# A change to a kernel

A Trainium2 kernel in Tile for eight cores. Each change is traced through the code before it is run; then its result is given, and at the end why.

## The inputs

From the reference program:

~~~python
kernel_name = 'mk_decoder_postln_d1_seqx_r4_5dc5e0'
~~~

The reference program's inputs, by name, type and shape, before any split over the cores:

~~~text
x: bfloat16 [4, 512, 256]
ctx_512: bfloat16 [4, 512, 128]
L0_attn_emb_weight: bfloat16 [32, 16]
L0_attn_qkv_w: bfloat16 [3072, 256]
L0_attn_o_w: bfloat16 [256, 1024]
L0_xattn_Wk: bfloat16 [256, 256]
L0_xattn_bk: bfloat16 [256]
L0_xattn_Wq: bfloat16 [256, 256]
L0_xattn_bq: bfloat16 [256]
L0_xattn_Wv: bfloat16 [256, 256]
L0_xattn_bv: bfloat16 [256]
L0_xattn_Wck: bfloat16 [128, 256]
L0_xattn_bck: bfloat16 [256]
L0_xattn_Wcq: bfloat16 [256, 256]
L0_xattn_bcq: bfloat16 [256]
L0_xattn_Wcv: bfloat16 [128, 256]
L0_xattn_bcv: bfloat16 [256]
L0_xattn_Wp: bfloat16 [256, 256]
L0_xattn_bp: bfloat16 [256]
L0_ffn_W1: bfloat16 [256, 64]
L0_ffn_b1: bfloat16 [64]
L0_ffn_W2: bfloat16 [64, 8]
L0_ffn_b2: bfloat16 [8]
L0_ffn_Wa: bfloat16 [8, 256, 1024]
L0_ffn_Wb: bfloat16 [8, 1024, 256]
~~~

## The kernel

This version passes the check below.

~~~python
import numpy as np
from concourse import mybir, bass
from concourse.masks import make_identity
from concourse.replica_groups import get_hbm_peer
FP = mybir.dt.float32
BF = mybir.dt.bfloat16
U32 = mybir.dt.uint32
AF = mybir.ActivationFunctionType
ALU = mybir.AluOpType
AX = mybir.AxisListType
EPS = 1e-5
FIRST = [0, 1, 2, 3, 4, 5, 6, 7, 8, 12, 16, 23, 32, 46, 64, 91]
def input_shard_spec():
    return {}
def bucket_onehot():
    oh = np.zeros((32, 768), np.float32)
    for u in range(768):
        rel = 511 - u
        d = sum(1 for f in FIRST if f <= abs(rel)) - 1
        oh[(16 if rel > 0 else 0) + d, u] = 1.0
    import ml_dtypes
    return oh.astype(ml_dtypes.bfloat16).view(np.uint16).view(np.float32)
def kernel(tc, ins, outs):
    nc = tc.nc
    out = outs[0]
    W = {k[3:] if k.startswith("L0_") else k: v for k, v in ins.items()}
    PE, DVE, ACT, POOL, SP = nc.tensor, nc.vector, nc.scalar, nc.gpsimd, nc.sync
    with tc.sbuf_pool(name="c", bufs=1) as cp, tc.sbuf_pool(name="w", bufs=4) as wp, tc.sbuf_pool(name="P", bufs=6) as pP, \
            tc.psum_pool(name="pS", bufs=2) as pS, tc.psum_pool(name="pO", bufs=2) as pO, \
            tc.psum_pool(name="pM", bufs=2) as pM, tc.manual_schedule():
        def T(shape, dt, name, tag=None):
            return cp.tile(shape, dt, name=name, tag=tag or name)
        def psM(shape, dt=FP):
            return pM.tile(shape, dt, name="m", tag="m")
        ohp = T([32, 384], FP, "ohp")
        oh_dram = nc.inline_tensor(bucket_onehot(), name="oh_dram")
        POOL.dma_start(out=ohp[:], in_=oh_dram[:, :])
        ohb = ohp[:].bitcast(BF)
        emb16 = T([32, 16], BF, "emb16")
        POOL.dma_start(out=emb16[:], in_=W["attn_emb_weight"][:, :])
        spid = SP.partition_id()
        b, hf = spid // 2, spid % 2
        apid = ACT.partition_id()
        ahf = apid % 2
        wnat = []
        for sec in range(3):
            t = T([128, 4, 256], BF, f"wnat{sec}")
            ACT.dma_start(out=t[:], in_=W["attn_qkv_w"][bass.ds(ahf * 512 + sec * 1024, 512)].rearrange("(t p) f -> p t f", p=128))
            wnat.append(t)
        xsb = T([128, 4, 256], BF, "xsb")
        SP.dma_start(out=xsb[:], in_=W["x"][bass.ds(b, 1)].rearrange("o (t p) f -> p (o t) f", p=128))
        ohb = ohp[:].bitcast(BF)
        junk = T([128, 512], BF, "junk")
        DVE.memset(junk[:], 0.0)
        dpid = DVE.partition_id()
        dhf = dpid % 2
        emb = T([32, 8], BF, "emb")
        DVE.tensor_copy(emb[:], emb16[:, bass.ds(dhf * 8, 8)])
        jp = psM([128, 512])
        def warm(n):
            for _ in range(n):
                PE.matmul(jp[:], junk[:, 0:128], junk[:], start=True, stop=True)
        warm(8)
        ident = T([128, 128], BF, "ident")
        make_identity(nc, ident[:])
        dcol = T([32, 128], BF, "dcol")
        POOL.tensor_tensor(dcol[:], ohb[:, 0:1].broadcast_to([32, 128]), ohb[:, 767:768].broadcast_to([32, 128]), ALU.subtract)
        V1 = T([128, 4, 8, 65], BF, "V1")
        POOL.memset(V1[:, :, :, 64:65], 1.0)
        ones_r = T([1, 512], BF, "ones_r")
        POOL.memset(ones_r[:], 1.0)
        ident2 = T([128, 128], BF, "ident2")
        ones_f = T([1, 128], FP, "ones_f")
        mcol = T([128, 1], BF, "mcol")
        epsc = T([128, 2], FP, "epsc")
        mhalf = T([128, 2], FP, "mhalf")
        tri = T([128, 128], BF, "tri")
        def late_consts():
            POOL.memset(epsc[:], EPS)
            POOL.memset(mhalf[:], -0.5)
            POOL.memset(mcol[:], 1.0 / 512)
            POOL.memset(ones_f[:], 1.0)
            POOL.memset(tri[:], 1.0)
            POOL.affine_select(out=tri[:], in_=tri[:], pattern=[[1, 128]], compare_op=ALU.is_ge, fill=0.0, base=0, channel_multiplier=-1)
            POOL.tensor_scalar(ident2[:], ident[:], 2.0, None, ALU.mult)
        xT = T([128, 2, 512], BF, "xT")
        def evac(eng, dst, src):
            if eng is ACT:
                ACT.copy(dst, src)
            else:
                DVE.tensor_copy(dst, src)
        def transposes(blocks):
            pt = psM([128, len(blocks) * 128], BF)
            for i, blk in enumerate(blocks):
                PE.transpose(pt[:, 128 * i:128 * i + 128], blk, ident[:])
            return pt
        def transpose_into(dst, blocks, eng):
            pt = transposes(blocks)
            evac(eng, dst, pt[:])
        wT = [T([128, 2, 512], BF, f"wT{sec}") for sec in range(3)]
        def wtrans(sec, eng):
            transpose_into(wT[sec][:].rearrange("p a b -> p (a b)"), [wnat[sec][:, i, c * 128:c * 128 + 128] for c in range(2) for i in range(4)], eng)
        QT = [T([128, 512], BF, f"QT{p}") for p in range(4)]
        KT = [T([128, 512], BF, f"KT{p}") for p in range(4)]
        def proj_one(dst, w, p, eng):
            pt = psM([128, 512])
            for c in range(2):
                PE.matmul(pt[:], w[:, c, p * 128:p * 128 + 128], xT[:, c, :], start=c == 0, stop=c == 1)
            evac(eng, dst[:], pt[:])
        def proj_q(p, eng=DVE):
            proj_one(QT[p], wT[0], p, eng)
        def proj_k(p, eng=DVE):
            proj_one(KT[p], wT[1], p, eng)
        def proj_v(t, eng=DVE):
            pt = psM([128, 512])
            for c in range(2):
                PE.matmul(pt[:], xT[:, c, t * 128:t * 128 + 128], wT[2][:, c, :], start=c == 0, stop=c == 1)
            evac(eng, V1[:, t, :, 0:64], pt[:].rearrange("p (h d) -> p h d", d=64))
        st = pS.tile([128, 2, 512], FP, name="S", tag="S")
        for i in range(2):
            PE.matmul(st[0:8, i, 0:384], emb[:], ohb[:, 384 * i:384 * i + 384], start=True, stop=True)
        PE.matmul(st[:, 0, 384:392], dcol[:], emb[:], start=True, stop=True)
        nfar = T([8, 1], FP, "nfar")
        DVE.tensor_scalar(nfar[:], st[0:8, 1, 383:384], -1.0, None, ALU.mult)
        tbl = T([8, 2, 384], BF, "tbl")
        ACT.activation(tbl[:], st[0:8, :, 0:384], AF.Exp, bias=nfar[:])
        cfar = T([128, 2, 8], FP, "cfar")
        for i in range(2):
            ACT.activation(cfar[:, i, :], st[:, 0, 384:392], AF.Exp, scale=1.0 - 2 * i)
        E = T([128, 8, 640], BF, "E")
        tflat = tbl[:].rearrange("p a b -> p (a b)")
        for h in range(8):
            sl = tflat[h:h + 1, 127:767]
            SP.dma_start(out=E[:, h, :], in_=bass.AP(sl.tensor, sl.offset, [list(sl.ap[0]), [-1, 128], [1, 640]]))
        transpose_into(xT[:].rearrange("p a b -> p (a b)"), [xsb[:, t, c * 128:c * 128 + 128] for c in range(2) for t in range(4)], DVE)
        warm(2)
        wtrans(0, DVE)
        warm(1)
        proj_q(0, ACT)
        wtrans(1, DVE)
        warm(2)
        proj_k(0, DVE)
        wtrans(2, ACT)
        V1c = T([128, 2, 8, 65], BF, "V1c")
        E2 = T([128, 8, 96], BF, "E2")
        def far_right(p):
            for h in (2 * p, 2 * p + 1):
                POOL.tensor_scalar(V1c[:, :, h, :], V1[:, 2:4, h, :], cfar[:, 0, h:h + 1], None, ALU.mult)
                POOL.tensor_scalar(E2[:, h, :], E[:, h, 288:384], cfar[:, 1, h:h + 1], None, ALU.mult)
        ctxn = T([128, 4, 128], BF, "ctxn")
        SP.dma_start(out=ctxn[:], in_=W["ctx_512"][bass.ds(b, 1)].rearrange("o (t p) f -> p (o t) f", p=128))
        xw = {}
        for n in ("Wck", "Wcv"):
            xw[n] = T([128, 1, 144], BF, n)
            POOL.memset(xw[n][:, :, 128:144], 0.0)
            SP.dma_start(out=xw[n][:, 0, 0:128], in_=W["xattn_" + n][:, bass.ds(hf * 128, 128)])
        for n in ("Wq", "Wk", "Wv", "Wcq"):
            xw[n] = T([128, 2, 144], BF, n)
            POOL.memset(xw[n][:, :, 128:144], 0.0)
            SP.dma_start(out=xw[n][:, :, 0:128], in_=W["xattn_" + n][:, bass.ds(hf * 128, 128)].rearrange("(t p) f -> p t f", p=128))
        brow = T([1, 4, 144], BF, "brow")
        POOL.memset(brow[:, :, 128:144], 0.0)
        for i, n in enumerate(("bq", "bk", "bcq", "bck")):
            SP.dma_start(out=brow[0:1, i, 0:128], in_=W["xattn_" + n][bass.ds(hf * 128, 128)].rearrange("(o f) -> o f", o=1))
        bvr = T([1, 2, 256], BF, "bvr")
        for i, n in enumerate(("bv", "bcv")):
            SP.dma_start(out=bvr[0:1, i, :], in_=W["xattn_" + n][:].rearrange("(o f) -> o f", o=1))
        ow = T([128, 2, 2, 512], BF, "ow")
        for i in range(2):
            half = hf if i == 0 else 1 - hf
            SP.dma_start(out=ow[:, i, :, :], in_=W["attn_o_w"][:, bass.ds(half * 512, 512)].rearrange("(t p) f -> p t f", p=128))
        wpn = T([128, 2, 256], BF, "wpn")
        SP.dma_start(out=wpn[:], in_=W["xattn_Wp"][:, :].rearrange("(t p) f -> p t f", p=128))
        wpj = T([128, 2, 256], BF, "wpj")
        for i in range(2):
            half = hf if i == 0 else 1 - hf
            SP.dma_start(out=wpj[:, i, :], in_=W["xattn_Wp"][bass.ds(half * 128, 128)])
        bp = T([1, 256], BF, "bp")
        SP.dma_start(out=bp[:], in_=W["xattn_bp"][:].rearrange("(o f) -> o f", o=1))
        w1b = T([128, 2, 64], BF, "w1b")
        SP.dma_start(out=w1b[:], in_=W["ffn_W1"][:, :].rearrange("(t p) f -> p t f", p=128))
        w2b = T([64, 8], BF, "w2b")
        SP.dma_start(out=w2b[:], in_=W["ffn_W2"][:, :])
        b12 = T([1, 72], BF, "b12")
        SP.dma_start(out=b12[:, 0:64], in_=W["ffn_b1"][:].rearrange("(o f) -> o f", o=1))
        SP.dma_start(out=b12[:, 64:72], in_=W["ffn_b2"][:].rearrange("(o f) -> o f", o=1))
        def slots(ap, h):
            return bass.AP(ap.tensor, ap.offset, [list(ap.ap[0]), [16, h], [1, 32]])
        xp = {n: T([128, xw[n].shape[1], 8, 32], BF, n + "p") for n in ("Wck", "Wcq", "Wk", "Wq")}
        bpd = T([1, 4, 8, 32], BF, "bpd")
        w1f = T([128, 2, 64], FP, "w1f")
        w2f = T([64, 8], FP, "w2f")
        b12f = T([1, 72], FP, "b12f")
        def pad_bias():
            for i in range(4):
                POOL.tensor_copy(bpd[:, i], slots(brow[0:1, i, :], 8))
        def pad_w(n):
            for c in range(xw[n].shape[1]):
                POOL.tensor_copy(xp[n][:, c], slots(xw[n][:, c, :], 8))
        def pad_weights():
            POOL.tensor_copy(w1f[:], w1b[:])
            POOL.tensor_copy(w2f[:], w2b[:])
            POOL.tensor_copy(b12f[:], b12[:])
        wa = T([128, 8, 2, 1024], BF, "wa")
        wb = T([128, 8, 8, 256], BF, "wb")
        pieces = []
        for z in range(8):
            for c in range(2):
                pieces.append((wa[:, z, c], W["ffn_Wa"][z, 128 * c:128 * c + 128]))
            for c in range(2):
                pieces.append((wb[:, z, 4 * c:4 * c + 4], W["ffn_Wb"][z, 512 * c:512 * c + 512].rearrange("(t p) f -> p t f", p=128)))
        sync_dep = mybir.DependencyInfo(mybir.DependencyClass.Sync, mybir.DependencyReason.DATA)
        def load_piece(after):
            if pieces:
                d, src = pieces.pop(0)
                i = SP.dma_start(out=d, in_=src)
                tc.add_manual_dep(i.ins, after.ins.name, sync_dep, reason="pace")
        rec = T([128, 96], FP, "rec")
        aT = [[[T([128, 2, 256], BF, f"aT{o}{q}{g}") for g in range(2)] for q in range(2)] for o in range(2)]
        yT = [[T([128, 256], BF, f"yT{o}{q}") for q in range(2)] for o in range(2)]
        omine = T([128, 2, 256], BF, "omine")
        oall = T([128, 8, 2, 256], BF, "oall")
        okm = T([128, 2], BF, "okm")
        okall = T([128, 8, 2], BF, "okall")
        shared = [t[:] for q in range(2) for t in aT[1][q]] + [t[:] for t in yT[1]] + [oall[:], okall[:]]
        x1 = T([128, 4, 256], BF, "x1", "wnat0")
        x1T = T([128, 2, 512], BF, "x1T", "wnat1")
        x2 = T([128, 4, 256], BF, "x2")
        x2T = T([128, 2, 512], BF, "x2T", "wnat2")
        owT = T([128, 8, 256], BF, "owT")
        with tc.collective(replica_groups=[list(range(8))], shared_outs=shared, sems=8) as cc:
            def psend(dst, src, sem):
                for arm in tc.SwitchCoreId([mybir.EngineType.Pool], n=128):
                    info = get_hbm_peer(arm.pa)
                    cc.remote_dma(dst, src, remote_sem=sem, pid=info.peer_pid, routing_id=info.peer_routing_id, dma_engine_mask=info.peer_dma_mask)
                cc.wait_inc(sem, 16, acquire=[dst])
            class Tile1:
                def __init__(self, qh, p, j):
                    self.qh, self.p, self.j = qh, p, j
                    self.plain = p == 0
                def S(self):
                    qh, p, j = self.qh, self.p, self.j
                    self.s = pS.tile([128, 2, 512], FP, name="S", tag="S")
                    for s in range(2):
                        kt = 2 * j + 1 - s
                        for i in range(2):
                            PE.matmul(self.s[:, i, 256 * s:256 * s + 256], KT[p][64 * i:64 * i + 64, kt * 128:kt * 128 + 128],
                                      QT[p][64 * i:64 * i + 64, qh * 256:qh * 256 + 256], start=True, stop=True)
                def X(self):
                    self.P = pP.tile([128, 2, 512], BF, name="P", tag="P")
                    return ACT.activation(self.P[:], self.s[:], AF.Exp, scale=0.125)
                def M(self):
                    qh, p, j, P = self.qh, self.p, self.j, self.P
                    c0 = qh * 256 - 128 * (2 * j + 1) + 384
                    if qh == 1 and j == 0:
                        v = P[:, :, 0:96]
                        DVE.tensor_tensor(v, v, E[:, 2 * p:2 * p + 2, c0:c0 + 96], ALU.mult)
                    elif qh == 0 and j == 1 and not self.plain:
                        v = P[:, :, 416:512]
                        DVE.tensor_tensor(v, v, E2[:, 2 * p:2 * p + 2, :], ALU.mult)
                    else:
                        e = E[:, 2 * p:2 * p + 2, c0:c0 + 256]
                        e = bass.AP(e.tensor, e.offset, [list(e.ap[0]), list(e.ap[1]), [128, 2], [1, 256]])
                        v = P[:].rearrange("p i (s f) -> p i s f", s=2)
                        DVE.tensor_tensor(v, v, e, ALU.mult)
                def PV(self):
                    qh, p, j, P = self.qh, self.p, self.j, self.P
                    if j == 0:
                        po_l1[0] = pO.tile([128, 2, 2, 65], FP, name="O", tag="O")
                    po = po_l1[0]
                    for s in range(2):
                        kt = 2 * j + 1 - s
                        v = V1c[:, kt - 2] if qh == 0 and j == 1 and not self.plain else V1[:, kt]
                        for i in range(2):
                            for qt in range(2):
                                PE.matmul(po[:, qt, i, :], P[:, i, 256 * s + 128 * qt:256 * s + 128 * qt + 128], v[:, 2 * p + i, :],
                                          start=(j == 0 and s == 0 and i == 0 and qt == 0), stop=(j == 1 and s == 1 and i == 1 and qt == 1), skip_group_check=True)
                def end0(self):
                    if self.j == 0:
                        return
                    po = po_l1[0]
                    o = (self.qh * 4 + self.p) * 4
                    rv = rec[:, o:o + 4].rearrange("p (t i) -> p t i", t=2)
                    DVE.reciprocal(rv, po[:, :, :, 64])
                    self.a = wp.tile([128, 2, 2, 64], BF, name="a", tag="a")
                    DVE.tensor_tensor(self.a[:], po[:, :, :, 0:64], rv.unsqueeze(3).broadcast_to([128, 2, 2, 64]), ALU.mult)
                def end1(self):
                    if self.j == 0:
                        return
                    qh, p = self.qh, self.p
                    pt = transposes([self.a[:, t].rearrange("p i d -> p (i d)") for t in range(2)])
                    DVE.tensor_copy(aT[0][qh][p // 2][:, p % 2, :], pt[:])
                    if p % 2:
                        g = p // 2
                        psend(aT[1][qh][g][:], aT[0][qh][g][:], cc.sems[qh * 2 + g])
            po_l1 = [None]
            def ln_a(po):
                stt = wp.tile([128, 2, 6], FP, name="bs", tag="bs")
                mv = wp.tile([128, 2, 2], FP, name="mv", tag="mv")
                rs = wp.tile([128, 2], FP, name="rs", tag="rs")
                for t in range(2):
                    DVE.bn_stats(stt[:, t, :], po[:, t, :])
                for t in range(2):
                    DVE.bn_aggr(mv[:, t, :], stt[:, t, :])
                POOL.tensor_tensor(rs[:], mv[:, :, 1], epsc[:], ALU.add)
                POOL.tensor_tensor(rs[:], rs[:], mhalf[:], ALU.pow)
                return po, mv, rs
            def ln_b(st, dst):
                po, mv, rs = st
                for t in range(2):
                    DVE.tensor_scalar(dst[:, t, :], po[:, t, :], mv[:, t, 0:1], rs[:, t:t + 1], ALU.subtract, ALU.mult)
            def to_T(src, dst, qh):
                pt = transposes([src[:, 2 * qh + t, c * 128:c * 128 + 128] for c in range(2) for t in range(2)])
                DVE.tensor_copy(dst[:, :, qh * 256:qh * 256 + 256], pt[:].rearrange("p (c t) -> p c t", c=2))
            held = {}
            def l1_out_a(qh):
                po = psM([128, 2, 256])
                for t in range(2):
                    PE.matmul(po[:, t, :], ident[:], xsb[:, 2 * qh + t, :], start=t == 0, stop=False, skip_group_check=True)
                for o in range(2):
                    for f in range(4):
                        for t in range(2):
                            PE.matmul(po[:, t, :], aT[o][qh][f // 2][:, f % 2, t * 128:t * 128 + 128], owT[:, o * 4 + f, :],
                                      start=False, stop=(o == 1 and f == 3 and t == 1), skip_group_check=True)
                held[1, qh] = ln_a(po)
            def l1_out_b(qh):
                ln_b(held[1, qh], x1[:, 2 * qh:2 * qh + 2, :])
            def owt(half, eng=DVE):
                transpose_into(owT[:, 4 * half:4 * half + 4, :].rearrange("p a b -> p (a b)"),
                               [ow[:, half, c, i * 128:i * 128 + 128] for i in range(4) for c in range(2)], eng)
            ctxT = T([128, 512], BF, "ctxT")
            QT2 = [T([128, 2, 256], BF, f"QT2{q}") for q in range(2)]
            KT2 = [T([128, 2, 256], BF, f"KT2{q}") for q in range(2)]
            QC2 = [T([128, 2, 256], BF, f"QC2{q}") for q in range(2)]
            KC2 = T([128, 2, 512], BF, "KC2")
            V2 = T([128, 4, 8, 17], BF, "V2")
            VC2 = T([128, 4, 8, 17], BF, "VC2")
            POOL.memset(V2[:, :, :, 16:17], 1.0)
            POOL.memset(VC2[:, :, :, 16:17], 1.0)
            bcol = T([128, 8], FP, "bcol")
            crow = T([1, 256], BF, "crow")
            def ctx_t():
                transpose_into(ctxT[:], [ctxn[:, t, :] for t in range(4)], DVE)
            bvc = T([128, 2], BF, "bvc")
            def ctx_bias():
                pt = psM([128, 512])
                for i, n in enumerate(("Wq", "Wk", "Wcq", "Wck")):
                    for g in range(2):
                        PE.matmul(pt[:, 2 * i + g:2 * i + g + 1], bpd[0:1, i, 4 * g:4 * g + 4, :].rearrange("p h d -> p (h d)"), ones_r[:, 0:1], start=True, stop=True)
                for c in range(2):
                    for i in range(2):
                        PE.matmul(pt[:, 8 + c:9 + c], bvr[0:1, i, 128 * c:128 * c + 128], ones_r[:, 0:1], start=i == 0, stop=i == 1)
                DVE.tensor_copy(bcol[:], pt[:, 0:8])
                DVE.tensor_copy(bvc[:], pt[:, 8:10])
            def ctx_crow():
                pc = psM([128, 512])
                for c in range(2):
                    PE.matmul(pc[0:1, 0:256], bvc[:, c:c + 1], wpn[:, c, :], start=c == 0, stop=False)
                PE.matmul(pc[0:1, 0:256], ones_r[:, 0:1], bp[:], start=False, stop=True)
                DVE.tensor_copy(crow[:], pc[0:1, 0:256])
            def ctx_k(g):
                pt = psM([128, 512])
                PE.matmul(pt[:], xp["Wck"][:, 0, 4 * g:4 * g + 4, :].rearrange("p h d -> p (h d)"), ctxT[:], start=True, stop=True)
                DVE.tensor_scalar(KC2[:, g, :], pt[:], bcol[:, 6 + g:7 + g], None, ALU.add)
            def ctx_v():
                pt = psM([128, 4, 128])
                for t in range(4):
                    PE.matmul(pt[:, t, :], ctxT[:, t * 128:t * 128 + 128], xw["Wcv"][:, 0, 0:128], start=True, stop=True)
                DVE.tensor_copy(VC2[:, :, :, 0:16], pt[:].rearrange("p t (h d) -> p t h d", d=16))
            def proj2(qh, n):
                q0 = qh * 256
                bi, dst = {"Wcq": (2, QC2), "Wq": (0, QT2), "Wk": (1, KT2)}[n]
                pt = psM([128, 2, 256])
                for g in range(2):
                    for c in range(2):
                        PE.matmul(pt[:, g, :], xp[n][:, c, 4 * g:4 * g + 4, :].rearrange("p h d -> p (h d)"), x1T[:, c, q0:q0 + 256], start=c == 0, stop=c == 1)
                for g in range(2):
                    DVE.tensor_scalar(dst[qh][:, g, :], pt[:, g, :], bcol[:, 2 * bi + g:2 * bi + g + 1], None, ALU.add)
            def proj2_v(qh):
                q0 = qh * 256
                pt = psM([128, 2, 128])
                for t in range(2):
                    for c in range(2):
                        PE.matmul(pt[:, t, :], x1T[:, c, q0 + t * 128:q0 + t * 128 + 128], xw["Wv"][:, c, 0:128], start=c == 0, stop=c == 1)
                DVE.tensor_copy(V2[:, 2 * qh:2 * qh + 2, :, 0:16], pt[:].rearrange("p t (h d) -> p t h d", d=16))
            po_l2 = [None]
            ysb = [wp.tile([128, 2, 2, 4, 16], BF, name="ysb", tag="ysb") for _ in range(2)]
            class Tile2:
                def __init__(self, qh, g, hp, kind, blocks, masked, first, last):
                    self.qh, self.g, self.hp, self.kind, self.blocks, self.masked, self.first, self.last = qh, g, hp, kind, blocks, masked, first, last
                def S(self):
                    qh, g = self.qh, self.g
                    self.s = pS.tile([128, 2, 512], FP, name="S", tag="S")
                    PE.matmul(self.s[:, 0, 0:384], junk[:, 0:128], junk[:, 0:384], start=True, stop=True)
                    for (kt, ql, qu, c0) in self.blocks:
                        for i in range(2):
                            hs = (2 * self.hp + i) * 32
                            if self.kind == "s":
                                lh = KT2[kt // 2][hs:hs + 16, g, (kt % 2) * 128:(kt % 2) * 128 + 128]
                                rh = QT2[qh][hs:hs + 16, g, ql:qu]
                            else:
                                lh = KC2[hs:hs + 16, g, kt * 128:kt * 128 + 128]
                                rh = QC2[qh][hs:hs + 16, g, ql:qu]
                            PE.matmul(self.s[:, i, c0:c0 + qu - ql], lh, rh, start=True, stop=True)
                def X(self):
                    b = self.blocks[-1]
                    n = b[3] + b[2] - b[1]
                    self.P = pP.tile([128, 2, 512], BF, name="P", tag="P")
                    return ACT.activation(self.P[:, :, 0:n], self.s[:, :, 0:n], AF.Exp, scale=0.25)
                def M(self):
                    if self.masked:
                        v = self.P[:].rearrange("p i (s f) -> p i s f", s=2)[:, :, :, 0:128]
                        DVE.tensor_tensor(v, v, tri[:].unsqueeze(1).unsqueeze(1).broadcast_to([128, 2, 2, 128]), ALU.mult)
                def PV(self):
                    if self.first:
                        po_l2[0] = pO.tile([128, 2, 4, 2, 17], FP, name="O", tag="O")
                    po = po_l2[0]
                    n = 0
                    last_kt = self.blocks[-1][0]
                    for (kt, ql, qu, c0) in self.blocks:
                        for i in range(2):
                            h = 4 * self.g + 2 * self.hp + i
                            for qt in range(ql // 128, qu // 128):
                                c = c0 + qt * 128 - ql
                                PE.matmul(po[:, qt, 2 * self.hp + i, 0 if self.kind == "s" else 1, :], self.P[:, i, c:c + 128],
                                          (V2 if self.kind == "s" else VC2)[:, kt, h, :], start=self.first and n == 0,
                                          stop=self.last and kt == last_kt and i == 1, skip_group_check=True)
                                n += 1
                def end0(self):
                    if not self.last:
                        return
                    po = po_l2[0]
                    o = 32 + (self.qh * 2 + self.g) * 16
                    rv = rec[:, o:o + 16].rearrange("p (a b c) -> p a b c", a=2, b=4)
                    DVE.reciprocal(rv, po[:, :, :, :, 16])
                    yy = wp.tile([128, 2, 4, 2, 16], BF, name="yy", tag="yy")
                    DVE.tensor_tensor(yy[:], po[:, :, :, :, 0:16], rv.unsqueeze(4).broadcast_to([128, 2, 4, 2, 16]), ALU.mult)
                    DVE.tensor_tensor(ysb[self.qh][:, :, self.g], yy[:, :, :, 0], yy[:, :, :, 1], ALU.add)
                def end1(self):
                    if not self.last or self.g == 0:
                        return
                    qh = self.qh
                    pt = transposes([ysb[qh][:, t].rearrange("p g h d -> p (g h d)") for t in range(2)])
                    DVE.tensor_copy(yT[0][qh][:], pt[:])
                    psend(yT[1][qh][:], yT[0][qh][:], cc.sems[4 + qh])
            def l2_out_a(qh):
                po = psM([128, 2, 256])
                for t in range(2):
                    PE.matmul(po[:, t, :], ident[:], x1[:, 2 * qh + t, :], start=t == 0, stop=False, skip_group_check=True)
                    PE.matmul(po[:, t, :], ones_r[:, 0:128], crow[:], start=False, stop=False, skip_group_check=True)
                for o in range(2):
                    for t in range(2):
                        PE.matmul(po[:, t, :], yT[o][qh][:, t * 128:t * 128 + 128], wpj[:, o, :], start=False, stop=(o == 1 and t == 1), skip_group_check=True)
                held[2, qh] = ln_a(po)
            def l2_out_b(qh):
                ln_b(held[2, qh], x2[:, 2 * qh:2 * qh + 2, :])
            tiles = [Tile1(qh, p, j) for qh in range(2) for p in range(4) for j in range(2)]
            for qh in range(2):
                for g in range(2):
                    kinds = [("c", [(0, 0, 256, 0), (1, 0, 256, 256)], False), ("c", [(2, 0, 256, 0), (3, 0, 256, 256)], False)]
                    if qh == 1:
                        kinds.append(("s", [(0, 0, 256, 0), (1, 0, 256, 256)], False))
                    kinds.append(("s", [(2 * qh, 0, 256, 0), (2 * qh + 1, 128, 256, 256)], True))
                    for hp in range(2):
                        for n, (kind, blocks, masked) in enumerate(kinds):
                            tiles.append(Tile2(qh, g, hp, kind, blocks, masked, hp == 0 and n == 0, hp == 1 and n == len(kinds) - 1))
            N = len(tiles)
            fill = {n: [] for n in range(N + 4)}
            def at(n, f, *a):
                fill[n].append(lambda: f(*a))
            at(0, proj_q, 1, DVE)
            at(0, proj_k, 1, DVE)
            at(0, proj_v, 0, ACT)
            at(0, proj_v, 1, DVE)
            at(1, proj_v, 2, ACT)
            at(1, proj_v, 3, DVE)
            at(1, lambda: [far_right(p) for p in range(1, 4)])
            at(2, proj_q, 2, ACT)
            at(2, proj_k, 2, DVE)
            at(2, pad_bias)
            at(6, pad_w, "Wck")
            at(6, pad_w, "Wcq")
            at(8, pad_w, "Wk")
            at(8, pad_w, "Wq")
            at(20, pad_weights)
            at(4, proj_q, 3, DVE)
            at(4, proj_k, 3, DVE)
            at(6, owt, 0, DVE)
            at(7, owt, 1, DVE)
            at(9, ctx_bias)
            at(9, ctx_t)
            at(10, ctx_k, 0)
            at(10, l1_out_a, 0)
            at(11, l1_out_b, 0)
            at(12, to_T, x1, x1T, 0)
            at(12, proj2, 0, "Wcq")
            at(13, ctx_v)
            at(13, proj2, 0, "Wk")
            at(14, proj2, 0, "Wq")
            at(14, proj2_v, 0)
            at(15, ctx_k, 1)
            at(16, ctx_crow)
            at(20, l1_out_a, 1)
            at(21, l1_out_b, 1)
            at(22, to_T, x1, x1T, 1)
            at(23, proj2, 1, "Wcq")
            at(24, proj2, 1, "Wk")
            at(25, proj2, 1, "Wq")
            at(26, proj2_v, 1)
            at(33, l2_out_a, 0)
            at(34, l2_out_b, 0)
            at(35, to_T, x2, x2T, 0)
            late_consts()
            tiles[0].S()
            for n in range(N + 3):
                if n + 1 < N:
                    tiles[n + 1].S()
                if n < N:
                    x = tiles[n].X()
                    if n >= 3:
                        load_piece(x)
                if 1 <= n <= N:
                    tiles[n - 1].PV()
                    tiles[n - 1].end0()
                if n < N:
                    tiles[n].M()
                if 2 <= n <= N + 1:
                    tiles[n - 2].end1()
                for f in fill[n]:
                    f()
            l2_out_a(1)
            l2_out_b(1)
            to_T(x2, x2T, 1)
            ok1 = T([128, 96], FP, "ok1")
            ok2 = T([128, 96], FP, "ok2")
            POOL.tensor_scalar(ok1[:], rec[:], 1e-30, None, ALU.is_ge)
            POOL.tensor_scalar(ok2[:], rec[:], 1e30, None, ALU.is_le)
            POOL.tensor_tensor(ok1[:], ok1[:], ok2[:], ALU.mult)
            okr = T([128, 1], FP, "okr")
            DVE.tensor_reduce(okr[:], ok1[:], axis=AX.X, op=ALU.min)
            DVE.tensor_copy(okm[:], okr[:].broadcast_to([128, 2]))
            cc.remote_dma_broadcast_einops(okall[:], okm[:], remote_sem=cc.sems[6], repeat="R p f -> S p R f")
            cc.wait_inc(cc.sems[6], 16, acquire=[okall[:]])
            x2o = T([128, 2, 256], BF, "x2o")
            x2To = T([128, 2, 256], BF, "x2To")
            DVE.tensor_copy(x2To[:], x2T[:, :, bass.ds(dhf * 256, 256)])
            DVE.tensor_copy(x2o[:], x2[:, bass.ds(dhf * 2, 2), :])
            pr = psM([128, 512])
            for c in range(2):
                for t in range(4):
                    PE.matmul(pr[:, c:c + 1], x2[:, t, c * 128:c * 128 + 128], mcol[:], start=t == 0, stop=t == 3)
            pool_T = T([128, 2], FP, "poolT")
            DVE.tensor_copy(pool_T[:], pr[:, 0:2])
            ph = psM([128, 512])
            for c in range(2):
                PE.matmul(ph[0:64, 0:1], w1f[:, c, :], pool_T[:, c:c + 1], start=c == 0, stop=False)
            PE.matmul(ph[0:64, 0:1], b12f[:, 0:64], ones_f[:, 0:1], start=False, stop=True)
            hb = T([64, 128], FP, "hb")
            ACT.activation(hb[:], ph[0:64, 0:1].broadcast_to([64, 128]), AF.Tanh)
            pl = psM([128, 512])
            PE.matmul(pl[:, 0:8], hb[:], w2f[:], start=True, stop=False)
            PE.matmul(pl[:, 0:8], ones_f[:], b12f[:, 64:72], start=False, stop=True)
            lg = T([128, 8], FP, "lg")
            DVE.tensor_copy(lg[:], pl[:, 0:8])
            top = T([128, 8], FP, "top")
            DVE.max(top[:], lg[:])
            tix = T([128, 8], U32, "tix")
            DVE.max_index(tix[:], top[:], lg[:])
            ntop = T([128, 1], FP, "ntop")
            DVE.tensor_scalar(ntop[:], top[:, 0:1], -1.0, None, ALU.mult)
            tw = T([128, 4], FP, "tw")
            ACT.activation(tw[:, 0:3], top[:, 0:3], AF.Exp, bias=ntop[:], accum_out=tw[:, 3:4])
            rw = T([128, 1], FP, "rw")
            DVE.reciprocal(rw[:], tw[:, 3:4])
            twn = T([128, 3], FP, "twn")
            DVE.tensor_scalar(twn[:], tw[:, 0:3], rw[:], None, ALU.mult)
            waz, wbz = [], []
            for z in range(3):
                r = DVE.value_load(tix[0:1, z:z + 1], min_val=0, max_val=7)
                ta = T([128, 2, 1024], BF, f"waz{z}", ("ow", "V1", "E")[z])
                DVE.tensor_copy(ta[:].rearrange("p c f -> p (c f)"), wa[:, bass.ds(r, 1)].rearrange("p o c f -> p (o c f)"))
                tb = T([128, 8, 256], BF, f"wbz{z}", ("owT", "wbz1", "wbz2")[z])
                DVE.tensor_scalar(tb[:].rearrange("p c f -> p (c f)"), wb[:, bass.ds(r, 1)].rearrange("p o c f -> p (o c f)"), twn[:, z:z + 1], None, ALU.mult)
                waz.append(ta)
                wbz.append(tb)
            acc = [pO.tile([128, 512], FP, name="O", tag="O") for _ in range(2)]
            for t in range(2):
                PE.matmul(acc[t][:, 0:256], ident2[:], x2o[:, t, :], start=True, stop=False)
            for z in range(3):
                for fh in range(2):
                    S = pS.tile([128, 2, 512], FP, name="S", tag="S")
                    for k in range(4):
                        f = fh * 4 + k
                        for c in range(2):
                            PE.matmul(S[:, k // 2, (k % 2) * 256:(k % 2) * 256 + 256], waz[z][:, c, f * 128:f * 128 + 128], x2To[:, c, :], start=c == 0, stop=c == 1)
                    hT = pP.tile([128, 4, 256], BF, name="P", tag="P")
                    ACT.activation(hT[:].rearrange("p a b -> p (a b)"), S[:].rearrange("p a b -> p (a b)"), AF.Gelu_apprx_tanh)
                    for k in range(4):
                        f = fh * 4 + k
                        for t in range(2):
                            PE.matmul(acc[t][:, 0:256], hT[:, k, t * 128:t * 128 + 128], wbz[z][:, f, :], start=False, stop=(z == 2 and f == 7))
            for t in range(2):
                stt = wp.tile([128, 6], FP, name="bs", tag="bs")
                mv = wp.tile([128, 2], FP, name="mv", tag="mv")
                rs = wp.tile([128, 1], FP, name="rs", tag="rs")
                DVE.bn_stats(stt[:], acc[t][:, 0:256])
                DVE.bn_aggr(mv[:], stt[:])
                POOL.tensor_tensor(rs[:], mv[:, 1:2], epsc[:, 0:1], ALU.add)
                POOL.tensor_tensor(rs[:], rs[:], mhalf[:, 0:1], ALU.pow)
                DVE.tensor_scalar(omine[:, t, :], acc[t][:, 0:256], mv[:, 0:1], rs[:], ALU.subtract, ALU.mult)
            cc.remote_dma_broadcast_einops(oall[:], omine[:], remote_sem=cc.sems[7], repeat="R p t f -> S p R t f")
            cc.wait_inc(cc.sems[7], 16, acquire=[oall[:]])
        SP.dma_start(out=out[:, :, :].rearrange("b (h t p) f -> p (b h) t f", h=2, p=128), in_=oall[:])
~~~

## The check

Each version is built for the chip and then run in the instruction-level simulator with its race detector on. The run must end, and the outputs must be finite and agree with the reference within bounds. A version can fail by a data race, a semaphore race, a deadlock, NaN or inf, wrong values, a read of memory that it has not written, or a refusal by the build. The simulator fills memory that was never written with NaN and refuses most reads of bytes that still belong to an earlier tile. Tile gives a tile its slot at its first write; tiles of one tag take their slots in the order in which the code first writes them, while other ready work may be reordered; a deadlock over slots is found when the kernel is built.

## Change 1, to the kernel above

~~~diff
--- before.py
+++ after.py
@@ -56,7 +56,7 @@
         dhf = dpid % 2
         emb = T([32, 8], BF, "emb")
         DVE.tensor_copy(emb[:], emb16[:, bass.ds(dhf * 8, 8)])
-        jp = psM([128, 512])
+        jp = pO.tile([128, 512], FP, name="O", tag="O")
         def warm(n):
             for _ in range(n):
                 PE.matmul(jp[:], junk[:, 0:128], junk[:], start=True, stop=True)
@@ -89,17 +89,19 @@
                 ACT.copy(dst, src)
             else:
                 DVE.tensor_copy(dst, src)
-        def transposes(blocks):
-            pt = psM([128, len(blocks) * 128], BF)
+        def transposes(blocks, ps=psM):
+            pt = ps([128, len(blocks) * 128], BF)
             for i, blk in enumerate(blocks):
                 PE.transpose(pt[:, 128 * i:128 * i + 128], blk, ident[:])
             return pt
-        def transpose_into(dst, blocks, eng):
-            pt = transposes(blocks)
+        def psO(shape, dt=FP):
+            return pO.tile(shape, dt, name="O", tag="O")
+        def transpose_into(dst, blocks, eng, ps=psM):
+            pt = transposes(blocks, ps)
             evac(eng, dst, pt[:])
         wT = [T([128, 2, 512], BF, f"wT{sec}") for sec in range(3)]
-        def wtrans(sec, eng):
-            transpose_into(wT[sec][:].rearrange("p a b -> p (a b)"), [wnat[sec][:, i, c * 128:c * 128 + 128] for c in range(2) for i in range(4)], eng)
+        def wtrans(sec, eng, ps=psM):
+            transpose_into(wT[sec][:].rearrange("p a b -> p (a b)"), [wnat[sec][:, i, c * 128:c * 128 + 128] for c in range(2) for i in range(4)], eng, ps)
         QT = [T([128, 512], BF, f"QT{p}") for p in range(4)]
         KT = [T([128, 512], BF, f"KT{p}") for p in range(4)]
         def proj_one(dst, w, p, eng):
@@ -136,11 +138,11 @@
         warm(2)
         wtrans(0, DVE)
         warm(1)
-        proj_q(0, ACT)
-        wtrans(1, DVE)
-        warm(2)
+        wtrans(1, ACT, psO)
+        warm(1)
+        proj_q(0, DVE)
         proj_k(0, DVE)
-        wtrans(2, ACT)
+        wtrans(2, ACT, psO)
         V1c = T([128, 2, 8, 65], BF, "V1c")
         E2 = T([128, 8, 96], BF, "E2")
         def far_right(p):
@@ -457,10 +459,10 @@
             tiles = [Tile1(qh, p, j) for qh in range(2) for p in range(4) for j in range(2)]
             for qh in range(2):
                 for g in range(2):
-                    kinds = [("c", [(0, 0, 256, 0), (1, 0, 256, 256)], False), ("c", [(2, 0, 256, 0), (3, 0, 256, 256)], False)]
+                    kinds = [("s", [(2 * qh, 0, 256, 0), (2 * qh + 1, 128, 256, 256)], True)]
                     if qh == 1:
                         kinds.append(("s", [(0, 0, 256, 0), (1, 0, 256, 256)], False))
-                    kinds.append(("s", [(2 * qh, 0, 256, 0), (2 * qh + 1, 128, 256, 256)], True))
+                    kinds += [("c", [(0, 0, 256, 0), (1, 0, 256, 256)], False), ("c", [(2, 0, 256, 0), (3, 0, 256, 256)], False)]
                     for hp in range(2):
                         for n, (kind, blocks, masked) in enumerate(kinds):
                             tiles.append(Tile2(qh, g, hp, kind, blocks, masked, hp == 0 and n == 0, hp == 1 and n == len(kinds) - 1))
@@ -470,36 +472,36 @@
                 fill[n].append(lambda: f(*a))
             at(0, proj_q, 1, DVE)
             at(0, proj_k, 1, DVE)
-            at(0, proj_v, 0, ACT)
-            at(0, proj_v, 1, DVE)
-            at(1, proj_v, 2, ACT)
-            at(1, proj_v, 3, DVE)
-            at(1, lambda: [far_right(p) for p in range(1, 4)])
+            at(1, proj_v, 0, ACT)
+            at(1, proj_v, 1, DVE)
+            at(2, proj_v, 2, ACT)
+            at(2, proj_v, 3, DVE)
+            at(2, lambda: [far_right(p) for p in range(1, 4)])
             at(2, proj_q, 2, ACT)
-            at(2, proj_k, 2, DVE)
-            at(2, pad_bias)
+            at(3, proj_k, 2, DVE)
+            at(3, pad_bias)
+            at(4, proj_q, 3, ACT)
+            at(5, proj_k, 3, DVE)
             at(6, pad_w, "Wck")
             at(6, pad_w, "Wcq")
+            at(7, owt, 0, ACT)
+            at(8, owt, 1, DVE)
             at(8, pad_w, "Wk")
             at(8, pad_w, "Wq")
-            at(20, pad_weights)
-            at(4, proj_q, 3, DVE)
-            at(4, proj_k, 3, DVE)
-            at(6, owt, 0, DVE)
-            at(7, owt, 1, DVE)
             at(9, ctx_bias)
-            at(9, ctx_t)
-            at(10, ctx_k, 0)
-            at(10, l1_out_a, 0)
-            at(11, l1_out_b, 0)
+            at(10, ctx_t)
+            at(11, l1_out_a, 0)
+            at(12, l1_out_b, 0)
             at(12, to_T, x1, x1T, 0)
-            at(12, proj2, 0, "Wcq")
-            at(13, ctx_v)
             at(13, proj2, 0, "Wk")
-            at(14, proj2, 0, "Wq")
+            at(13, proj2, 0, "Wq")
             at(14, proj2_v, 0)
-            at(15, ctx_k, 1)
-            at(16, ctx_crow)
+            at(14, ctx_k, 0)
+            at(15, proj2, 0, "Wcq")
+            at(15, ctx_v)
+            at(17, ctx_k, 1)
+            at(18, ctx_crow)
+            at(19, pad_weights)
             at(20, l1_out_a, 1)
             at(21, l1_out_b, 1)
             at(22, to_T, x1, x1T, 1)
@@ -519,15 +521,15 @@
                     x = tiles[n].X()
                     if n >= 3:
                         load_piece(x)
+                if 2 <= n <= N + 1:
+                    tiles[n - 2].end1()
+                for f in fill[n]:
+                    f()
                 if 1 <= n <= N:
                     tiles[n - 1].PV()
                     tiles[n - 1].end0()
                 if n < N:
                     tiles[n].M()
-                if 2 <= n <= N + 1:
-                    tiles[n - 2].end1()
-                for f in fill[n]:
-                    f()
             l2_out_a(1)
             l2_out_b(1)
             to_T(x2, x2T, 1)
~~~

### Trace

1. The diff, hunk by hunk.
 - `jp` moves from pool pM tag "m" to pool pO tag "O" (2 slots, one bank each).
 - `transposes`, `transpose_into` and `wtrans` gain a pool argument; `psO` is new.
 - Prologue: `wtrans(1, ACT, psO)` now precedes `proj_q(0, DVE)`; `wtrans(2, ACT, psO)` also uses tag "O"; one `warm(2)` becomes `warm(1)`.
 - `kinds`: the masked "s" tile goes first and the "c" tiles last (buffers `po_l2`, `P`, tag "S").
 - `fill`: `proj_v`, `proj_q`, `proj_k`, `far_right`, `owt`, `ctx_*`, `proj2` and `l1_out_*` change trips (QT, KT, V1, V1c, E2, KC2, VC2, QC2, owT).
 - Main loop: `end1` and `fill[n]` move ahead of `PV(n-1)`, `end0(n-1)` and `M(n)`.

2. The "O" slots in the prologue. `jp` is 512 fp32, which is 2 KiB, so it fits one bank. `psO([128, 1024], BF)` is also 2 KiB. `jp` takes the first slot at `warm(8)` and the `wtrans(1)` tile takes the second. The third "O" tile is that of `wtrans(2)`, and it can reuse the slot of `jp` only after the last `warm(1)`. That call stands before `proj_q(0, DVE)`, hence before `wtrans(2)`. The first `po_l1` tile, at n=1, then needs the `wtrans(1)` slot, which the ACT copy into `wT[1]` has freed. There is no cycle. The PSUM page of the Trainium skill lets ScalarE read PSUM at any dtype and lets a transpose write its input dtype, so the bf16 evacuation is legal.

3. Does `psO` exist when `wtrans` is called? `psO` is defined between `transposes` and `transpose_into`, and its first call is in the prologue below. `wT[0]` is written before `proj_q(0)` and `wT[1]` before `proj_k(0)`. Closed.

4. Loop order now. In trip n: `tiles[n + 1].S()`, `X(n)`, `end1(n-2)`, `fill[n]`, `PV(n-1)`, `end0(n-1)`, `M(n)`. Consequently `fill[n]` can serve `PV(n-1)`, but `S(n+1)` still precedes `fill[n]`.

5. V1 before its readers. `PV(0)` at n=1 reads kt 1 and 0; `proj_v` 0 and 1 are in fill[1], earlier in that same trip. `PV(1)` at n=2 reads kt 3 and 2 with p=0, so plain V1; `proj_v` 2 and 3 are in fill[2], again earlier. `far_right` follows them in fill[2]. E2 is first read by `M(3)` at n=3, V1c by `PV(3)` at n=4. All are written by then.

6. QT and KT before `S`. The tile index for qh=0 is 2p + j. Tile 0 (p=0) uses the prologue results. Tile 2 (p=1) has its `S` at n=1, and `proj_q`/`proj_k` 1 are in fill[0]: fine. Tile 4 (p=2, j=0) has its `S` at n=3, as the first statement of the trip. `proj_q` 2 is in fill[2], so QT[2] is written. Where is KT[2] written? `at(3, proj_k, 2, DVE)` puts it in fill[3], which runs later in trip 3 than `tiles[4].S()`. The read is `KT[p][64 * i:64 * i + 64, kt * 128:kt * 128 + 128]` with p=2 and kt=1, 0.

7. Could anything else have written KT[2] first? `KT = [T([128, 512], BF, f"KT{p}") ...]` gives each its own name and tag, and the only writer is the `evac(eng, dst[:], pt[:])` inside `proj_k`. Nothing initialises it. Could scheduling move the write ahead of the read? Dependencies are taken from program order, so the later write to KT2 is ordered after the earlier read rather than before it. The tile also gets its slot only at first write, so the read refers to a tile that has no contents. The suspicion stands.

8. The same pattern for p=3. Tile 6 has its `S` at n=5; `proj_q` 3 is in fill[4], but `at(5, proj_k, 3, DVE)` is in fill[5], after `S(6)`. KT[3] is read unwritten too. Before the change both pairs ran one trip earlier (fill 2 and fill 4), ahead of the reads.

9. Masked tile first in layer 2. Its blocks end at c0 256 + 128, so n = 384, and both `self.s[:, 0, 0:384]` (the junk matmul, then scores) and `self.s[:, 1, 0:384]` are written. The mask covers columns 0–127 and 256–383. `start=self.first and n == 0` fires once per po tile, clearing the bank's bits; each later column range overwrites once, then adds. The last tile is now "c" with last kt 3, so `stop` is still set. This closes.

10. Layer 2 sources. Tile 16 ("s") has `S` at n=15; QT2[0] and KT2[0] come from fill[13]. Tile 17 ("c") has `S` at n=16; QC2[0] comes from fill[15] and KC2 g=0 from fill[14]. `PV(16)` at n=17 needs V2 from fill[14]; `PV(17)` at n=18 needs VC2 from fill[15]. g=1 starts at tile 22, `S` at n=21, with KC2 g=1 from fill[17]. qh=1 starts at tile 28, `S` at n=27, after fills 23–25. All hold.

11. Exchange and pM. The last qh=0 `psend` of layer 1 is in `end1(7)` at n=9, before `l1_out_a(0)` in fill[11]; owT comes from fills 7 and 8. `l1_out_b(0)` in fill[12] runs before `to_T`. `l1_out_a` holds one "m" slot from 11 to 12, leaving the other for the users between. No stall is seen.

12. Weighing. The slot moves, tile order and V1 timing close. The unwritten KT[2] read in `S(4)` happens on every core and every schedule, with KT[3] behind it. The forecast is a read of never-written memory. Should the read be allowed through, NaN from the scores would be the form instead; an allocation stall is a smaller chance.

Verdict before the run: it reads memory that it has not written, or goes out of bounds (chance of passing: 3 in 100).

### Result

The version read memory that it had not written, or went out of bounds.

~~~text
concourse.bass_interp.WorkerFailure: Worker process crashed during simulation: 1 (exit code 1), 2 (exit code 1), 3 (exit code 1), 4 (exit code 1), 5 (exit code 1), 6 (exit code 1), 7 (exit code 1), 8 (exit code 1)
Worker 1 raised RuntimeError: Attempt to read data for sbuf tensor KT2_172 (id: 34) accessed memory that's uninitialized
(The other workers' errors are in this exception's `raised`, and on stderr.)
~~~

## Trying a fix

Step 6 found this fault: `KT2_172` is `KT[2]`, the SBUF tensor that `tiles[4].S()` reads in trip 3 before fill[3]. Step 8 names the same slip for `KT[3]`. Each `proj_k` must run one trip earlier, beside its `proj_q`; the new loop order can stay.

~~~diff
--- before.py
+++ after.py
@@ -479,8 +479,8 @@
             at(2, lambda: [far_right(p) for p in range(1, 4)])
             at(2, proj_q, 2, ACT)
-            at(3, proj_k, 2, DVE)
+            at(2, proj_k, 2, DVE)
             at(3, pad_bias)
             at(4, proj_q, 3, ACT)
-            at(5, proj_k, 3, DVE)
+            at(4, proj_k, 3, DVE)
             at(6, pad_w, "Wck")
             at(6, pad_w, "Wcq")
~~~

`KT[2]` is now written in fill[2], ahead of `S(4)` in trip 3, and `KT[3]` in fill[4], ahead of `S(6)` in trip 5. Each extra projection takes an "m" slot and evacuates it at once, and `l1_out_a` holds none before trip 11, so no slot cycle arises. The other producers, the masked-first order and the "O" slots close by count. A later fault hidden by the early stop remains the small risk. Chance of passing: 91 in 100.

The patched version passed the check.

The pass confirms that with `proj_k` 2 in fill[2] and 3 in fill[4] nothing reads unwritten memory; the patched version was not run on a chip. This cures the fault by order alone. It gives up only the change's placing of those two projections one trip later; the new loop order and the rest stay. No run showed the `KT[3]` read or tested its hunk alone; the loop order shows the need for it.

## Why change 1 failed

The code gives the rule: a tensor with one writer and no initial contents must be written before its first read in program order, and `S(n+1)` is issued before `fill[n]`. In the passing kernel fills 2 and 4 held these projections, each one trip ahead of its reader.

A chip would be harmed: the scores of tiles 4 and 6, which are heads 4 to 7 for the first 256 queries and the first 256 keys, would use whatever SBUF held, by the code alone. Not run on a chip.

The trace in hindsight. The forecast was right, and for the real cause. Steps 6 and 7 decided it: the first gave the order, the second excluded another writer. The fault of step 8 is not shown by the failing run, which stopped earlier; the patched version mends it too. Two details are false and do not touch the forecast. Step 7 places the `evac(eng, dst[:], pt[:])` inside `proj_k`, but it stands in `proj_one`, which `proj_k` calls. Step 1 lists `proj_q` among the fills that change trips, and step 8 says that both pairs ran one trip earlier, but `proj_q` 2 and 3 stand in fills 2 and 4 before and after change 1, and only `proj_k` 2 and 3 of those pairs moved.

To carry over. When work moves between the trips of a software pipeline, check each producer's trip against the earliest statement that reads it; here `S(n+1)` reads before `fill[n]` writes, so a tile's K projection must stand at least two trips before its index.
